# A change to a kernel

A Trainium2 kernel in raw Bass. Each change is traced through the code before it is run; then its result is given, and at the end why.

## The inputs

From the reference program:

~~~python
kernel_name = 'mk_conv_preact_d4_conv_nhwc128_r2_d8515e'
~~~

The reference program's inputs, by name, type and shape:

~~~text
x: float32 [1, 256, 256, 64]
L0_conv_Wa1: float32 [64, 16]
L0_conv_ba1: float32 [16]
L0_conv_Wa2: float32 [64, 16]
L0_conv_ba2: float32 [16]
L0_conv_Wb1: float32 [64, 16]
L0_conv_bb1: float32 [16]
L0_conv_Wb2: float32 [64, 16]
L0_conv_bb2: float32 [16]
L0_conv_ln2_g: float32 [16]
L0_conv_ln2_b: float32 [16]
L0_conv_Wg: float32 [64, 64]
L0_conv_bg: float32 [64]
L0_conv_Wz: float32 [16, 64]
L0_conv_bz: float32 [64]
L1_conv_mask: float32 [1, 256, 256]
L1_conv_pi_w: float32 [64, 64]
L1_conv_gi_w: float32 [64, 64]
L1_conv_pi_b: float32 [64]
L1_conv_gi_b: float32 [64]
L1_conv_po_w: float32 [64, 32]
L1_conv_go_w: float32 [64, 32]
L1_conv_po_b: float32 [64]
L1_conv_go_b: float32 [64]
L1_conv_ni_w: float32 [64]
L1_conv_ni_b: float32 [64]
L1_conv_no_w: float32 [32]
L1_conv_no_b: float32 [32]
L2_conv_norm_in_w: float32 [64]
L2_conv_norm_in_b: float32 [64]
L2_conv_g_in_w: float32 [128, 64]
L2_conv_p_in_w: float32 [128, 64]
L2_conv_g_out_w: float32 [64, 64]
L2_conv_norm_out_w: float32 [64]
L2_conv_norm_out_b: float32 [64]
L2_conv_p_out_w: float32 [64, 64]
L3_conv_src_mask: float32 [1, 256]
L3_conv_norm_scale: float32 [64]
L3_conv_norm_bias: float32 [64]
L3_conv_W_left: float32 [64, 64]
L3_conv_b_left: float32 [64]
L3_conv_W_right: float32 [64, 64]
L3_conv_b_right: float32 [64]
L3_conv_W_lgate: float32 [64, 64]
L3_conv_b_lgate: float32 [64]
L3_conv_W_rgate: float32 [64, 64]
L3_conv_b_rgate: float32 [64]
L3_conv_W_ogate: float32 [64, 64]
L3_conv_b_ogate: float32 [64]
L3_conv_out_norm_scale: float32 [64]
L3_conv_out_norm_bias: float32 [64]
L3_conv_W_out: float32 [64, 64]
L3_conv_b_out: float32 [64]
~~~

## The kernel

This version passes the check below. Parts that the changes do not touch are left out, as marked.

~~~python
from contextlib import ExitStack
import numpy as np
import concourse.bass as bass
from concourse import mybir
F32 = mybir.dt.float32
BF16 = mybir.dt.bfloat16
F32R = mybir.dt.float32r
ALU = mybir.AluOpType
ACT = mybir.ActivationFunctionType
ds = bass.ds
P = 128
N = 256
C = 64
HALF = N * N // 2
T = 512
NT = HALF // T
JP = 8
SETS = {1: 4, 2: 4, 4: 2}
PITCH = HALF + 1024
K_ID, K_C64, K_C32, K_C16, K_GRP, K_SUM, K_EPS5, K_EPS6, K_POW, K_SEL = (
# ... lines 21 to 24 left out
def constants():
# ... lines 26 to 28 left out
    for at, n in ((K_C64, 64), (K_C32, 32), (K_C16, 16)):
# ... lines 30 to 33 left out
    for use, at in SEL.items():
        nq, tiles = (1, JP) if use == "project" else (use, SETS[use])
        cz = C // nq
        for j in range(tiles):
            for part in range(3):
                for q in range(nq):
                    for h in range(2):
                        col = K_SEL + (at + j) * P + q * 2 * cz + h * cz
# ... lines 42 to 45 left out
def at_least(eng, sem, value):
    if not isinstance(value, int) or value > 0:
        eng.wait_ge(sem, value)
class Steps:
    def __init__(self, sem):
        self.sem, self.n = sem, 0
    def done(self, instruction):
        instruction.then_inc(self.sem, 1)
        self.n += 1
    def wait(self, eng):
# ... lines 56 to 82 stand in the diff
        self.spent = []
        def sb(name, shape, dt=F32):
            return ctx.enter_context(nc.sbuf_tensor(name, shape, dt))
        self.xT = sb("xT", [P, HALF])
        self.w = sb("w", [P, len(WEIGHTS), P])
# ... lines 88 to 105 stand in the diff
        self.gate_d = nc.dram_tensor("gate_rows", (P, PITCH), F32).ap()
        self.rstd_d = nc.dram_tensor("rstd_parts", (3, 2 * HALF), BF16).ap()
    def area(self, shape, at, dt=F32):
        n = int(np.prod(shape))
        words = n if dt == F32 else (n + 1) // 2
        ap = self.work[:, at:at + words]
        if dt != F32:
            ap = ap.bitcast(dt)
        if len(shape) == 2:
            ap = ap.rearrange("p (a b) -> p a b", a=shape[0])
        if len(shape) == 3:
            ap = ap.rearrange("p (a b c) -> p a b c", a=shape[0], b=shape[1])
        assert at + words <= self.work.shape[1], (shape, at)
        return ap, at + words
    def sems(self, phase, names):
        if not self.spent or self.spent[-1][0] != phase:
            if len(self.spent) >= 2:
                for s in self.spent[-2][1]:
                    self.nc.gpsimd.sem_clear(s)
            if len(self.spent) >= 3:
                for s in self.spent[-3][1]:
                    self.nc.release_semaphore(s)
            self.spent.append((phase, []))
        found = [self.nc.alloc_semaphore(f"{phase}_{n}") for n in names.split()]
        self.spent[-1][1].extend(found)
        return found
def weight_layout(ins):
    w = np.zeros((P, len(RAW), P), np.float32)
    def put(name, r, c, block):
        w[r:r + block.shape[0], SLOT[name], c:c + block.shape[1]] = block
    for h in range(2):
        for s in range(2):
            for k, ab in enumerate("ab"):
                put("w12", h * C, s * 64 + h * 32 + k * 16, ins[f"L0_conv_W{ab}{s + 1}"])
        put("wg", h * C, h * C, ins["L0_conv_Wg"])
        for q in range(4):
            put(f"wz{q}", q * 32 + h * 16, h * C, ins["L0_conv_Wz"])
        for name in ("gi", "pi"):
            put(name, h * C, h * C, ins[f"L1_conv_{name}_w"].T)
# ... lines 145 to 156 stand in the diff
    for s in range(2):
        for h in range(2):
            for k, ab in enumerate("ab"):
                v[s * 64 + h * 32 + k * 16:s * 64 + h * 32 + k * 16 + 16, VEC["b12"]] = ins[f"L0_conv_b{ab}{s + 1}"]
# ... lines 161 to 167 stand in the diff
    nc, ins, bank = core.nc, core.ins, core.bank
    consts, at = core.area([K_ALL], 0)
    zc_t, at = core.area([P], at)
    w = lambda name: core.w[:, SLOT[name], :]
    col = lambda name: core.vec[:, VEC[name]:VEC[name] + 1]
    def columns(names, first=0, last=None):
        at = SLOT[names[0]]
        return core.w[:, at + first:at + (last or len(names)), :].rearrange("p n m -> p (n m)")
    cuts = [(n, a, min(a + 4, len(f[0]))) for n, f in enumerate(FOLDS) for a in range(0, len(f[0]), 4)]
    with ExitStack() as ctx:
        landed, placed, zc_made, bias_mm, bias_sb, turned, scaled, centred, kept = core.sems(
            "prep", "landed placed zc_made bias_mm bias_sb turned scaled centred kept")
        block = ctx.enter_context(nc.Block())
        @block.sync
        def _(sp):
            sp.dma_start(core.w[:, 0:len(RAW), :], ins["weights"]).then_inc(landed, 16)
            sp.dma_start(core.vec[:, :], ins["vectors"]).then_inc(landed, 16)
        @block.tensor
# ... lines 186 to 192 stand in the diff
            for n, (f, first, last) in enumerate(cuts):
                names, centre = FOLDS[f][0], FOLDS[f][4]
                pe.wait_ge(scaled, f + 1)
                at_least(pe, kept, n - 3)
                pe.matmul(bank[2 + n % 4][:, 0:(last - first) * P], consts[:, centre:centre + P],
                          columns(names, first, last), start=True, stop=True).then_inc(centred, 1)
        @block.vector
        def _(dve):
            dve.wait_ge(landed, 48)
            dve.tensor_scalar(zc_t, consts[:, K_C64:K_C64 + P], col("out_norm_scale"), None,
                              ALU.mult).then_inc(zc_made, 1)
            dve.wait_ge(bias_mm, 1)
            for names, _, scale, _, _ in FOLDS:
                dve.tensor_scalar(columns(names), columns(names), col(scale), None, ALU.mult).then_inc(scaled, 1)
# ... lines 207 to 215 left out
        def _(act):
            act.dma_start(consts, ins["constants"]).then_inc(landed, 16)
            act.wait_ge(landed, 48)
            for dst, at, n in ((core.ident, K_ID, P), (core.c64, K_C64, P), (core.grp, K_GRP, P),
                               (core.summer, K_SUM, 2 * (JP - 1) + 32), (core.cols, K_EPS5, 3)):
                nc.scalar.copy(dst[:, :], consts[:, at:at + n]).then_inc(placed, 1)
# ... lines 222 to 229 left out
def enter(core):
    nc, bank = core.nc, core.bank
    KC = 8
    x = core.ins["x"].rearrange("a (h p) (n k) c -> (a n) p h k c", h=2, k=KC)
    loads = N // KC
    xin, at = core.area([4, 2 * KC * C], 0)
    xpix, at = core.area([4, KC * 2 * C], at)
    xT = core.xT[:, :].rearrange("q (p k) -> q p k", k=N)
    with ExitStack() as ctx:
        paired_v, paired_a, turned, kept, counted = core.sems("enter", "paired_v paired_a turned kept counted")
        landed = core.sems("enter", "in0 in1 in2 in3")
# ... lines 241 to 249 left out
        def pair(eng, copy, i, b):
            eng.wait_ge(landed[b], 32 * i + 32)
# ... lines 252 to 271 left out
        def _(pe):
            def turn(i, b):
                sem, value = pairs(i, b)
                pe.wait_ge(sem, value)
                for half in range(2):
                    at_least(pe, kept, 8 * i + 2 * b + half - 7)
                    for k in range(4):
                        at = (4 * half + k) * P
                        mm = pe.transpose(bank[2 * b + half][:, k * P:(k + 1) * P], xpix[:, b, at:at + P],
# ... lines 281 to 284 left out
        def _(dve):
            def count(i, b):
                for half in range(2):
                    t = 8 * i + 2 * b + half
                    dve.wait_ge(turned, t + 1)
                    dve.bn_stats(core.stats[:, ds(t, 1), :].rearrange("p a s -> p (a s)"),
                                 bank[2 * b + half][:, :]).then_inc(counted, 1)
# ... lines 292 to 300 left out
        def _(act):
            def keep(i, b):
                for half in range(2):
                    t = 8 * i + 2 * b + half
                    act.wait_ge(counted, t + 1)
                    nc.scalar.copy(xT[:, :, ds(4 * t, 4)],
                                   bank[2 * b + half][:, :].rearrange("q (k p) -> q p k", p=P)).then_inc(kept, 1)
# ... lines 308 to 315 left out
def fold_group_norm(core, layer):
    nc, bank = core.nc, core.bank
    f = core.fold
    mean_var, gmean, dev, spread, gvar, r, b = (f[:, 0:2], f[:, 2:3], f[:, 3:4], f[:, 4:5], f[:, 5:6], f[:, 6:7], f[:, 7:8])
    b12, bg, ub = f[:, 8:9], f[:, 9:10], f[:, 10:11]
    w = lambda name: core.w[:, SLOT[name], :]
    with ExitStack() as ctx:
        dve_s, pe_s, pow_s = core.sems(f"fold{layer}", "dve pe pow")
        block = ctx.enter_context(nc.Block())
        @block.vector
        def _(dve):
            step = Steps(dve_s)
# ... lines 328 to 330 left out
            step.wait(dve)
            step.done(dve.tensor_tensor(dev, mean_var[:, 0:1], gmean, ALU.subtract))
            step.wait(dve)
# ... lines 334 to 339 left out
            if layer == 0:
# ... lines 341 to 343 left out
                step.done(dve.tensor_tensor(b12, bank[2][:, 0:1], core.vec[:, VEC["b12"]:VEC["b12"] + 1], ALU.add))
                step.done(dve.tensor_tensor(bg, bank[3][:, 0:1], core.vec[:, VEC["bg"]:VEC["bg"] + 1], ALU.add))
            else:
                step.done(dve.tensor_scalar(w("center"), core.c64[:, :], r, None, ALU.mult))
                dve.wait_ge(pe_s, 3)
                step.done(dve.tensor_copy(ub, bank[2][:, 0:1]))
                names = PROJECTIONS[layer]
                raw = core.w[:, SLOT[names[0]]:SLOT[names[0]] + len(names), :]
                hi, lo = core.w_hi[:, 0:len(names), :], core.w_lo[:, 0:len(names), :]
                step.done(dve.tensor_scalar(hi, raw, r, None, ALU.mult))
# ... lines 354 to 359 stand in the diff
            pool.tensor_tensor(r, gvar, core.cols[:, 2:3], ALU.pow).then_inc(pow_s, 1)
        @block.tensor
        def _(pe):
            pe.wait_ge(dve_s, 1)
            pe.matmul(bank[0][:, 0:1], core.grp[:, :], mean_var[:, 0:1], start=True, stop=True).then_inc(pe_s, 1)
            pe.wait_ge(dve_s, 4)
# ... lines 366 to 373 left out
def project0(core, b12):
    nc, bank, xT = core.nc, core.bank, core.xT
    first, at = core.area([4, T], 0)
    prod, at = core.area([4, T], at)
    hid, at = core.area([4, T], at)
# ... lines 379 to 386 left out
    with ExitStack() as ctx:
        mm, one, two, act_s = core.sems("proj0", "mm one two act")
        stored = core.sems("proj0", "st0 st1 st2 st3")
        block = ctx.enter_context(nc.Block())
        @block.tensor
        def _(pe):
            def pair(p, b):
                for k in range(2):
                    t = 2 * p + k
                    at_least(pe, two, t - 3)
                    pe.matmul(bank[2 * (b % 2) + k][:, :], wst, xT[:, ds(t * T, T)], start=True,
                              stop=True).then_inc(mm, 1)
            each_pair(pe.Fori, pair)
        @block.scalar
        def _(act):
            def factors(p, b):
                for k in range(2):
                    t, f = 2 * p + k, 2 * (b % 2) + k
                    act.wait_ge(mm, t + 1)
                    at_least(act, two, t - 3)
                    nc.scalar.activation(first[0:64, f, :], bank[f][0:64, :], ACT.Identity,
                                         bias=b12[0:64, :]).then_inc(one, 1)
# ... lines 409 to 419 left out
        def _(dve):
            def pair(p, b):
                for k in range(2):
# ... lines 423 to 425 left out
                    dve.scalar_tensor_tensor(out=prod[64 * k:64 * k + 64, b, :], in0=bank[f][64:128, :],
                                             scalar=b12[64:128, :], in1=first[0:64, f, :], op0=ALU.add,
                                             op1=ALU.mult).then_inc(two, 1)
            each_pair(dve.Fori, pair)
        @block.sync
        def _(sp):
            with sp.Fori(0, NT // 8) as i:
                for b in range(4):
                    i_at = known(sp, i)
                    sp.wait_ge(act_s, 4 * i + b + 1)
                    for k in range(2):
                        sp.dma_start(dst[ds(i_at, 1), :, 2 * b + k, :].rearrange("a q t -> q (a t)"),
                                     hid[64 * k:64 * k + 64, b, :]).then_inc(stored[b], 16)
            for s in stored:
# ... lines 440 to 458 stand in the diff
    bias = lambda name: core.bias[:, BIAS[name]:BIAS[name] + 1]
    w_part = {name: (core.w_hi[:, n, :], core.w_lo[:, n, :]) for n, name in enumerate(PROJECTIONS[layer])}
# ... lines 461 to 467 stand in the diff
                body(g, g % 2, j)
        with loop(1, groups // 2 - 1) as i:
            for e in range(2):
                for j in range(JP):
                    body(2 * i + e, e, j)
        for g in range(groups - 2, groups):
            for j in range(JP):
                body(g, g % 2, j)
# ... lines 476 to 508 stand in the diff
                    factor(t + 2, g, e, j + 2)
# ... lines 510 to 531 stand in the diff
            slots(pe.Fori, tile)
        @block.scalar
        def _(act):
# ... lines 535 to 555 stand in the diff
                    act.wait_ge(gate_mm, NG * t + m + 1)
                    if m == 0:
# ... lines 558 to 608 stand in the diff
                    r = result(j, gate_of[m])
                    dve.scalar_tensor_tensor(out=r, in0=VB[(NV * j + m) % 2][:, :], scalar=bias(values[m]),
                                             in1=r, op0=ALU.add, op1=ALU.mult).then_inc(val_sb, 1)
                step = j - SUMMED
                if step in (0, 1) and within(g + 1, groups):
                    invert(g + 1, step)
                if step in (2, 3) and within(g + 1, groups):
# ... lines 616 to 621 stand in the diff
            split(0, 0, 1)
            normed(0, 0)
            normed(1, 1)
            slots(dve.Fori, tile)
        @block.sync
        def _(sp):
            with sp.Fori(0, NT // 4) as i:
                for k in range(4):
                    at = known(sp, (4 * i + k) * T)
                    sp.wait_ge(val_sb, i * (4 * NV) + NV * (k + 1))
                    for m in range(NG):
                        sp.dma_start(dsts[m][:, ds(at, T)], result(k, m)).then_inc(stored[k], 16)
            for s in stored:
                sp.wait_ge(s, 16 * NG * (NT // 4))
def make_mask(core, layer, mask):
    nc = core.nc
    with ExitStack() as ctx:
        landed, rep, made = core.sems(f"mask{layer}", "landed rep made")
        block = ctx.enter_context(nc.Block())
        if layer == 1:
            @block.sync
            def _(sp):
                sp.dma_start(mask, core.ins["L1_conv_mask"].rearrange("a (h p) k -> p (a h) k", h=2)).then_inc(landed, 16)
# ... lines 645 to 647 left out
        m2, at = core.area([P], 6000)
        m1, at = core.area([N], at)
        ones, at = core.area([P], at)
# ... lines 651 to 662 left out
        def _(dve):
# ... lines 664 to 668 left out
            for k in range(2):
                dve.tensor_scalar(mask[:, k, :], core.bank[1][:, 0:N], mcol[:, k:k + 1], None,
                                  ALU.mult).then_inc(made, 1)
def mix(core, layer, part, channels, rows, offsets, turns, z_row, cz, mask, sums):
    nc, bank = core.nc, core.bank
    z0, s1, s2 = sums
    at = 4 * 2 * N
    ab, at = core.area([8, 2 * N], at)
    tt, at = core.area([4, 2 * N], at)
    zs, at = core.area([2, 2 * N], at)
    dev, at = core.area([4, 2 * N], at)
# ... lines 680 to 683 left out
    TB = [[bank[0], bank[1]], [bank[2], bank[3]]]
    ZB = [bank[4], bank[5]]
    with ExitStack() as ctx:
        (masked_a, masked_b, turn_mm, ta_sb, tb_sb, z_mm, z_sb, dev_sb, sq_sb, s1_sb, s2_sb, begun,
         s2_zero) = core.sems(f"mix{layer}{part}", "masked_a masked_b turn_mm ta_sb tb_sb z_mm z_sb dev_sb sq_sb "
# ... lines 689 to 723 left out
        def _(pe):
# ... lines 725 to 729 left out
            def turn(c, b):
                for o in range(2):
                    if turns[o]:
# ... lines 733 to 735 left out
                        for kk in range(2):
                            for r in range(2):
                                mm = pe.transpose(TB[o][b % 2][:, kk * N + r * P:kk * N + r * P + P],
                                                  x[:, r, kk * P:kk * P + P], core.ident[:, :])
                        mm.then_inc(turn_mm, 1)
            def product(c, b):
                for o in range(2):
                    if turns[o]:
                        pe.wait_ge(t_sb[o], c + 1)
                    else:
                        ready(c, b, o)
                at_least(pe, z_sb, c - 1)
                a, x = operand(0, b), operand(1, b)
                for r in range(2):
                    for kk in range(2):
                        mm = pe.matmul(ZB[b % 2][:, r * N:r * N + N], a[:, kk, r * P:r * P + P], x[:, kk, :],
                                       start=(kk == 0), stop=(kk == 1))
                mm.then_inc(z_mm, 1)
# ... lines 754 to 760 left out
        def _(act):
# ... lines 762 to 771 left out
            def square(c, b):
                act.wait_ge(s1_sb, c + 1)
                nc.scalar.activation(dev[:, b, :], dev[:, b, :], ACT.Square).then_inc(sq_sb, 1)
# ... lines 775 to 826 left out
        def _(pool):
            def mask_a(c, b):
                if mask is not None:
                    pool.wait_ge(landed[b], (c - b) * 8 + 32)
                    pool.tensor_tensor(loaded(0, b), loaded(0, b), mask.rearrange("p h k -> p (h k)"),
                                       ALU.mult).then_inc(masked_a, 1)
            def squares(c, b):
                pool.wait_ge(sq_sb, c + 1)
                at_least(pool, s2_sb, c)
                pool.tensor_tensor(s2, s2, dev[:, b, :], ALU.add).then_inc(s2_sb, 1)
# ... lines 837 to 849 left out
def fold_sums(core, layer, cz, sums):
    nc = core.nc
    z0, s1, s2 = sums
    at = 4 * 2 * N
    mean, at = core.area([2 * N], at)
    var, at = core.area([2 * N], at)
    rec, at = core.area([2 * N], at)
    parts, at = core.area([3, 2 * N], at, BF16)
    eps = core.cols[:, 1:2] if layer == 3 else core.cols[:, 0:1]
    with ExitStack() as ctx:
        dve_s, root, stored = core.sems(f"var{layer}", "dve root stored")
        block = ctx.enter_context(nc.Block())
        @block.vector
        def _(dve):
            step = Steps(dve_s)
            def then(ins):
                step.done(ins)
                step.wait(dve)
# ... lines 868 to 878 left out
        def _(act):
            act.wait_ge(dve_s, 4)
            nc.scalar.activation(mean, var, ACT.Sqrt, bias=eps).then_inc(root, 1)
# ... lines 882 to 888 left out
def finish(core, layer, nq, bg):
    nc, bank, xT = core.nc, core.bank, core.xT
    cz = C // nq
    J = SETS[nq]
    sets = NT // nq
    groups = sets // J
    out_w = {0: [f"wz{q}" for q in range(4)], 1: ["po0", "po1"], 2: ["pout"], 3: ["wout"]}[layer]
    stored_gate = layer >= 2
    FAC, GB, OB = [bank[0], bank[1]], [bank[2], bank[3]], bank[4:8]
    z, at = core.area([2, J, T], 0)
# ... lines 899 to 905 stand in the diff
    out_b = vec("b_out") if layer == 3 else bias(out_w[0])
    gate_b = bg if layer == 0 else bias("go0") if layer == 1 else None
    z_loads = 4 * nq
    def each_set(loop, body):
        for g in range(2):
            for j in range(J):
# ... lines 912 to 925 left out
        at = j * nq + q - n
# ... lines 927 to 933 left out
    def ring(j, q, n):
        return (j * nq + q) % n
    with ExitStack() as ctx:
        fac_mm, zn_sb, gate_mm, gate_sb, out_mm, term_sb, x_sb, stat_sb, cen_mm, cen_sb, zeroed = core.sems(
            f"fin{layer}", "fac_mm zn_sb gate_mm gate_sb out_mm term_sb x_sb stat_sb cen_mm cen_sb zeroed")
        landed = core.sems(f"fin{layer}", "in0 in1")
        gates_in = core.sems(f"fin{layer}", "gate0 gate1")
        block = ctx.enter_context(nc.Block())
        @block.sync
        def _(sp):
            def load(g, e):
# ... lines 945 to 947 left out
                for q in range(nq):
                    sp.dma_start(z[q * 2 * cz:(q + 1) * 2 * cz, e, :, :].rearrange("p j t -> p (j t)"),
                                 core.z_d[0:2 * cz, ds(column[q], J * T)]).then_inc(landed[e], 16)
                    for n in range(3):
                        r = 32 * n + q * 2 * J
                        src = core.rstd_d[n:n + 1, :].rearrange("a (h s t) -> s (a h) t", h=2, t=T)
                        sp.dma_start(parts[r:r + 2 * J, e, :], src[ds(tile[q], J), :, :]).then_inc(landed[e], 16)
                if stored_gate:
                    at_least(sp, cen_sb if layer == 3 else term_sb, J * (g - 1))
                    sp.dma_start(gate[:, e, :, :].rearrange("p j t -> p (j t)"),
                                 core.gate_d[:, ds(column[0], J * T)]).then_inc(gates_in[e], 16)
            sp.wait_ge(zeroed, 1)
# ... lines 960 to 965 left out
        def _(pe):
            def factor(g, e, j):
# ... lines 968 to 970 left out
                pe.matmul(FAC[j % 2][:, :], core.sel[:, SEL[nq] + j, :], parts[:, e, :], start=True,
                          stop=True).then_inc(fac_mm, 1)
            def gate_product(g, j, q, name, moving):
                at_least(pe, gate_sb, number(g, j, q) - 1)
                pe.matmul(GB[q % 2][:, :], w(name), moving, start=True, stop=True).then_inc(gate_mm, 1)
            def out_product(g, j, q, moving):
                at_least(pe, x_sb if layer == 3 else term_sb, number(g, j, q) - 3)
                pe.matmul(OB[ring(j, q, 4)][:, :], w(out_w[q]), moving, start=True, stop=True).then_inc(out_mm, 1)
# ... lines 979 to 981 left out
            def one_set(g, e, j):
# ... lines 983 to 985 left out
                if layer == 3:
                    pe.wait_ge(zn_sb, g * J + j + 1)
                    at_least(pe, cen_sb, g * J + j - 1)
                    pe.matmul(GB[j % 2][:, :], w("zc"), zn[:, j % 2, :], start=True, stop=True).then_inc(cen_mm, 1)
# ... lines 990 to 1006 left out
        if not stored_gate:
            @block.scalar
            def _(act):
                def one_set(g, e, j):
                    for q in range(nq):
                        t = number(g, j, q)
                        act.wait_ge(gate_mm, t + 1)
                        at_least(act, term_sb, t - 3)
                        nc.scalar.activation(gate[:, ring(j, q, 4), :], GB[q % 2][:, :], ACT.Sigmoid,
                                             bias=gate_b).then_inc(gate_sb, 1)
                each_set(act.Fori, one_set)
        if layer < 3:
            @block.gpsimd
            def _(pool):
                def one_set(g, e, j):
# ... lines 1022 to 1028 stand in the diff
            def statistics(g, j, q):
                t = number(g, j, q)
                dve.wait_ge(x_sb, t + 1)
                dve.bn_stats(core.stats[:, ds(t, 1), :].rearrange("p a s -> p (a s)"),
                             xT[:, columns(g, j, q)]).then_inc(stat_sb, 1)
            def normed(g, e, j):
                s = g * J + j
                if j == 0:
                    dve.wait_ge(landed[e], 8 * z_loads * (g - e) + 16 * z_loads)
                dve.wait_ge(fac_mm, s + 1)
                at_least(dve, out_mm if layer < 3 else cen_mm, nq * (s - 1))
                dve.tensor_tensor(zn[:, j % 2, :], FAC[j % 2][:, :], z[:, e, j, :], ALU.mult).then_inc(zn_sb, 1)
            def gate_of(g, e, j, q):
# ... lines 1042 to 1045 left out
                dve.wait_ge(gate_sb, number(g, j, q) + 1)
                return gate[:, ring(j, q, 4), :]
            def gated(g, e, j):
                dve.wait_ge(cen_mm, g * J + j + 1)
                at_least(dve, out_mm, g * J + j - 1)
                dve.scalar_tensor_tensor(out=term[:, j % 2, :], in0=GB[j % 2][:, :], scalar=vec("out_norm_bias"),
                                         in1=gate_of(g, e, j, 0), op0=ALU.add, op1=ALU.mult).then_inc(cen_sb, 1)
            def residual(g, j):
                x = xT[:, columns(g, j, 0)]
                dve.wait_ge(out_mm, g * J + j + 1)
                dve.scalar_tensor_tensor(out=x, in0=OB[j % 4][:, :], scalar=out_b, in1=x, op0=ALU.add,
                                         op1=ALU.add).then_inc(x_sb, 1)
            def one_set(g, e, j):
                ahead = later(g, e, j, 1)
                if ahead:
                    normed(*ahead)
                if layer == 3:
                    gated(g, e, j)
                    before = earlier(g, j, 0, 2)
                    if before:
                        residual(before[0], before[1])
                    return
                for q in range(nq):
# ... lines 1069 to 1076 stand in the diff
                        statistics(*before)
            dve.memset(parts, 0.0).then_inc(zeroed, 1)
            normed(0, 0, 0)
            each_set(dve.Fori, one_set)
            for n in (2, 1):
                g, j, q = earlier(groups, 0, 0, n)
# ... lines 1083 to 1086 left out
def leave(core):
    nc, bank = core.nc, core.bank
    KC = 8
    dst = core.out.rearrange("a (h p) (n k) c -> (a n) p h k c", h=2, k=KC)
    stores = N // KC
    res, at = core.area([4, 2 * KC * C], 0)
    xT = core.xT[:, :].rearrange("q (p k) -> q p k", k=N)
# ... lines 1094 to 1099 left out
    with ExitStack() as ctx:
        turned, kept_a, kept_v = core.sems("leave", "turned kept_a kept_v")
        stored = core.sems("leave", "st0 st1 st2 st3")
# ... lines 1103 to 1105 left out
        def _(pe):
            for n in range(stores):
                for half in range(2):
                    at_least(pe, kept[half], n - 3)
                    for k in range(4):
                        mm = pe.transpose(bank[2 * (n % 4) + half][:, k * P:(k + 1) * P],
                                          xT[:, :, n * KC + 4 * half + k], core.ident[:, :])
                    mm.then_inc(turned, 1)
        def keep(half, eng, copy):
            def one(n, b):
                eng.wait_ge(turned, 2 * n + half + 1)
                at_least(eng, stored[b], 8 * (n - b))
                to = res[:, b, :].rearrange("p (h k c) -> p h k c", h=2, k=KC)
                copy(to[:, :, 4 * half:4 * half + 4, :],
                     bank[2 * b + half][:, :].rearrange("p (k h c) -> p h k c", k=4, h=2)).then_inc(kept[half], 1)
# ... lines 1121 to 1128 left out
        def _(sp):
            with sp.Fori(0, stores // 4) as i:
                for b in range(4):
# ... lines 1132 to 1134 left out
                    for h in range(2):
                        sp.dma_start(dst[ds(at, 1), :, h, :, :].rearrange("a p k c -> p (a k c)"),
                                     res[:, b, h * KC * C:(h + 1) * KC * C]).then_inc(stored[b], 16)
            for s in stored:
                sp.wait_ge(s, 8 * stores)
def build(nc, ins, out):
    with ExitStack() as ctx:
        core = Core(nc, ctx, ins, out)
        sums = [core.area([2 * N], n * 2 * N)[0] for n in range(3)]
        mask, _ = core.area([2, N], 3 * 2 * N)
        rows = lambda first, n: core.hid_d[first:first + n, 0:HALF]
# ... lines 1146 to 1149 left out
        mix(core, 0, 0, 16, (rows(0, 64), rows(0, 64)), (0, 16), (True, False), 0, 16, None, sums)
        fold_sums(core, 0, 16, sums)
        finish(core, 0, 4, bg)
        _, _, ub, gmean = fold_group_norm(core, 1)
        project(core, 1, ["gi"], ["pi"], ub, gmean)
        make_mask(core, 1, mask)
        mix(core, 1, 0, 16, (rows(0, P), rows(0, P)), (0, 16), (True, True), 0, 32, mask, sums)
        mix(core, 1, 1, 16, (rows(0, P), rows(0, P)), (32, 48), (False, False), 16, 32, mask, sums)
# ... lines 1158 to 1171 stand in the diff
def kernel(**inputs):
    import concourse.bacc as bacc
    from concourse.bass_utils import run_bass_kernel_spmd
    nc = bacc.Bacc("TRN2", target_bir_lowering=False, num_devices=1)
    arrays, ins = {}, {}
    inputs = {name: np.asarray(a) for name, a in inputs.items()}
    used = {name: inputs[name] for name in ("x", "L1_conv_mask", "L3_conv_src_mask")}
    for name, a in {**used, "weights": weight_layout(inputs), "vectors": vector_layout(inputs),
# ... lines 1180 to 1182 left out
        ins[name] = nc.dram_tensor(f"in_{name}", a.shape, mybir.dt.from_np(a.dtype), kind="ExternalInput").ap()
# ... lines 1184 to 1187 left out
~~~

## The check

Each version is built for the chip and then run in the instruction-level simulator with its race detector on. The run must end, and the outputs must be finite and agree with the reference within bounds. A version can fail by a data race, a semaphore race, a deadlock, NaN or inf, wrong values, a read of memory that it has not written, or a refusal by the build. The simulator fills memory that was never written with NaN and refuses most reads of bytes that still belong to an earlier tile.

## Change 1, to the kernel above

~~~diff
--- before.py
+++ after.py
@@ -56,27 +56,28 @@
         at_least(eng, self.sem, self.n)
 RAW = (["w12", "wg"] + [f"wz{q}" for q in range(4)]
        + ["gi", "pi", "po0", "po1", "go0", "go1"]
-       + ["gl", "gr", "gate", "pl", "pr", "pout"]
-       + ["lg", "rg", "og", "left", "right", "wout"])
+       + ["g2", "p2", "go2", "pout"]
+       + ["g3", "p3", "go3", "wout"])
 WEIGHTS = RAW + ["zc"]
 SLOT = {name: n for n, name in enumerate(WEIGHTS)}
 SLOT["center"] = SLOT["w12"]
 VECTORS = ["b12", "bg", "bz", "ln2_g", "ln2_b",
            "pi_b", "gi_b", "po_b", "go_b", "ni_w", "ni_b", "no_w", "no_b",
            "norm_in_w", "norm_in_b", "norm_out_w", "norm_out_b",
-           "norm_scale", "norm_bias", "b_left", "b_right", "b_lgate", "b_rgate", "b_ogate",
+           "norm_scale", "norm_bias", "b_gates", "b_values", "b_ogate",
            "out_norm_scale", "out_norm_bias", "b_out"]
 VEC = {name: n for n, name in enumerate(VECTORS)}
 FOLDS = [([f"wz{q}" for q in range(4)], ["bz"] * 4, "ln2_g", "ln2_b", K_C16),
          (["gi", "pi"], ["gi_b", "pi_b"], "ni_w", "ni_b", K_C64),
          (["po0", "po1", "go0", "go1"], ["po_b", "po_b", "go_b", "go_b"], "no_w", "no_b", K_C32),
-         (["gl", "gr", "gate", "pl", "pr"], [None] * 5, "norm_in_w", "norm_in_b", K_C64),
+         (["g2", "p2", "go2"], [None] * 3, "norm_in_w", "norm_in_b", K_C64),
          (["pout"], [None], "norm_out_w", "norm_out_b", K_C64),
-         (["lg", "rg", "og", "left", "right"], ["b_lgate", "b_rgate", "b_ogate", "b_left", "b_right"],
-          "norm_scale", "norm_bias", K_C64)]
+         (["g3", "p3", "go3"], ["b_gates", "b_values", "b_ogate"], "norm_scale", "norm_bias", K_C64)]
 FOLDED = [(name, b, f[3]) for f in FOLDS for name, b in zip(f[0], f[1])]
 BIAS = {name: n for n, (name, _, _) in enumerate(FOLDED)}
-PROJECTIONS = {1: ["gi", "pi"], 2: ["gl", "gr", "gate", "pl", "pr"], 3: ["lg", "rg", "og", "left", "right"]}
+PROJECTIONS = {1: ["gi", "pi"], 2: ["g2", "p2"], 3: ["g3", "p3"]}
+OUTPUT_GATE = {2: "go2", 3: "go3"}
+STACKED = ["g2", "p2", "g3", "p3"]
 class Core:
     def __init__(self, nc, ctx, ins, out):
         self.nc, self.ins, self.out = nc, ins, out
@@ -88,18 +89,19 @@
         self.ident = sb("ident", [P, P])
         self.c64 = sb("c64", [P, P])
         self.grp = sb("grp", [P, P])
-        self.summer = sb("summer", [P, 2 * (JP - 1) + 32])
+        self.summer = sb("summer", [P, 2 * (JP - 1) + 32], F32R)
         self.cols = sb("cols", [P, 3])
         self.sel = sb("sel", [P, NSEL, P], BF16)
         self.vec = sb("vec", [P, len(VECTORS)])
         self.bias = sb("bias", [P, len(FOLDED)])
         self.stats = sb("stats", [P, NT, 6])
         self.fold = sb("fold", [P, 16])
-        self.w_hi = sb("w_hi", [P, 5, P], F32R)
-        self.w_lo = sb("w_lo", [P, 5, P], F32R)
-        self.h_hi = sb("h_hi", [P, 2, T], F32R)
-        self.h_lo = sb("h_lo", [P, 2, T], F32R)
-        self.work = sb("work", [P, 11776])
+        self.w_hi = sb("w_hi", [P, 2, P], F32R)
+        self.w_lo = sb("w_lo", [P, 2, P], F32R)
+        self.h_parts = sb("h_parts", [P, 2, 2, T], F32R)
+        self.sq_hi = sb("sq_hi", [P, 2, T], F32R)
+        self.sq_lo = sb("sq_lo", [P, T], F32R)
+        self.work = sb("work", [P, 11264])
         self.bank = [ctx.enter_context(nc.psum_tensor(f"bank{n}", [P, T], F32)) for n in range(8)]
         self.hid_d = nc.dram_tensor("hidden_rows", (2 * P, PITCH), F32).ap()
         self.z_d = nc.dram_tensor("z_rows", (P, PITCH), F32).ap()
@@ -145,12 +147,12 @@
         for name in ("po", "go"):
             for q in range(2):
                 put(f"{name}{q}", q * 64 + h * 32, h * C, ins[f"L1_conv_{name}_w"].T)
-        for name, raw, at in (("gl", "g_in_w", 0), ("gr", "g_in_w", C), ("pl", "p_in_w", 0), ("pr", "p_in_w", C),
-                              ("gate", "g_out_w", 0), ("pout", "p_out_w", 0)):
-            put(name, h * C, h * C, ins[f"L2_conv_{raw}"][at:at + C, :].T)
-        for name, raw in (("lg", "lgate"), ("rg", "rgate"), ("og", "ogate"), ("left", "left"), ("right", "right"),
-                          ("wout", "out")):
-            put(name, h * C, h * C, ins[f"L3_conv_W_{raw}"])
+        for name, raw, at in (("g2", "g_in_w", 0), ("p2", "p_in_w", 0), ("go2", "g_out_w", h * C),
+                              ("pout", "p_out_w", h * C)):
+            put(name, h * C, at, ins[f"L2_conv_{raw}"].T)
+        for name, raw, at in (("g3", "lgate", 0), ("g3", "rgate", C), ("p3", "left", 0), ("p3", "right", C),
+                              ("go3", "ogate", h * C), ("wout", "out", h * C)):
+            put(name, h * C, at, ins[f"L3_conv_W_{raw}"])
     return w
 def vector_layout(ins):
     v = np.zeros((P, len(VECTORS)), np.float32)
@@ -161,7 +163,8 @@
     layer = {**dict.fromkeys(VECTORS[1:5], "L0"), **dict.fromkeys(VECTORS[5:13], "L1"),
              **dict.fromkeys(VECTORS[13:17], "L2"), **dict.fromkeys(VECTORS[17:], "L3")}
     for name, l in layer.items():
-        raw = ins[f"{l}_conv_{name}"]
+        sides = {"b_gates": ("b_lgate", "b_rgate"), "b_values": ("b_left", "b_right")}.get(name, (name,))
+        raw = np.concatenate([ins[f"{l}_conv_{side}"] for side in sides])
         v[:, VEC[name]] = np.tile(raw, P // raw.shape[0])
     return v
 def load_weights(core):
@@ -186,7 +189,8 @@
         def _(pe):
             pe.wait_ge(landed, 48)
             for n, (name, _, shift) in enumerate(FOLDED):
-                mm = pe.matmul(bank[0][:, n:n + 1], w(name), col(shift), start=True, stop=True)
+                rows = slice(0, C if name in STACKED else P)
+                mm = pe.matmul(bank[0][:, n:n + 1], w(name)[rows, :], col(shift)[rows, :], start=True, stop=True)
             mm.then_inc(bias_mm, 1)
             pe.wait_ge(zc_made, 1)
             pe.transpose(bank[1][:, 0:P], zc_t, consts[:, K_ID:K_ID + P]).then_inc(turned, 1)
@@ -354,6 +358,9 @@
                 step.wait(dve)
                 step.done(dve.scalar_tensor_tensor(out=lo, in0=raw, scalar=r, in1=hi.bitcast(F32), op0=ALU.mult,
                                                    op1=ALU.subtract))
+                if layer in OUTPUT_GATE:
+                    name = OUTPUT_GATE[layer]
+                    step.done(dve.tensor_scalar(w(name), w(name), r, None, ALU.mult))
         @block.gpsimd
         def _(pool):
             pool.wait_ge(dve_s, 5)
@@ -440,19 +447,21 @@
                 sp.wait_ge(s, 32 * (NT // 8))
 def project(core, layer, gates, values, ub, gmean):
     nc, bank, xT = core.nc, core.bank, core.xT
+    stacked = layer >= 2
     NG, NV = len(gates), len(values)
-    AHEAD = JP + 7
-    SUMMED = (2 * JP - AHEAD) % JP
+    AHEAD = 2 * JP
+    SUMMED = 1
     SPLIT = 6
+    PARTS = 2 if stacked else 1
+    HS = 4 if stacked else 2
     U, STAT, FAC, GB, VB = [bank[0], bank[1]], bank[2], bank[3], [bank[4], bank[5]], [bank[6], bank[7]]
     sq, at = core.area([2, T], 0)
-    h, at = core.area([2, T], at)
-    sd, at = core.area([T], at)
-    rec, at = core.area([T], at)
-    rest, at = core.area([T], at)
+    h, at = core.area([HS, T], at)
+    rows, at = core.area([T], at)
+    rec, rest, sd = (rows[32 * n:32 * n + 32, :] for n in range(3))
     parts, at = core.area([2, T], at, BF16)
     res, at = core.area([4, NG * T], at)
-    hi, lo = core.h_hi, core.h_lo
+    h_parts, sq_hi, sq_lo = core.h_parts, core.sq_hi, core.sq_lo
     groups = NT // JP
     eps = core.cols[0:32, 1:2] if layer == 3 else core.cols[0:32, 0:1]
     w = lambda name: core.w[:, SLOT[name], :]
@@ -461,7 +470,7 @@
     of_gate = {0: 0, NG - 1: NV - 1}
     gate_of = [0, NG - 1][:NV]
     result = lambda j, m: res[:, j % 4, m * T:m * T + T]
-    dsts = [core.hid_d[of_gate[m] * P:(of_gate[m] + 1) * P, :] if m in of_gate else core.gate_d for m in range(NG)]
+    dsts = ([core.hid_d[0:P, :], core.gate_d, core.hid_d[P:2 * P, :]] if stacked else [core.hid_d[0:P, :]])
     def slots(loop, body):
         for g in range(2):
             for j in range(JP):
@@ -476,33 +485,44 @@
     def within(t, n=NT):
         return not isinstance(t, int) or t < n
     with ExitStack() as ctx:
-        (u_mm, sq_sb, sum_mm, sd_sb, split_s, fac_mm, h_sb, hi_sb, lo_sb, gate_mm, val_mm, gate_sb, val_sb,
-         zeroed) = core.sems(f"proj{layer}", "u_mm sq_sb sum_mm sd_sb split fac_mm h_sb hi_sb lo_sb gate_mm val_mm "
-                             "gate_sb val_sb zeroed")
+        (u_mm, sq_sb, sq_hi_sb, sq_lo_sb, sum_mm, sd_sb, split_s, fac_mm, h_sb, hi_sb, lo_sb, gate_mm, val_mm,
+         gate_sb, val_sb, zeroed) = core.sems(f"proj{layer}", "u_mm sq_sb sq_hi_sb sq_lo_sb sum_mm sd_sb split fac_mm "
+                                              "h_sb hi_sb lo_sb gate_mm val_mm gate_sb val_sb zeroed")
         stored = core.sems(f"proj{layer}", "st0 st1 st2 st3")
         block = ctx.enter_context(nc.Block())
+        def low_square(eng, t, j):
+            eng.wait_ge(sq_hi_sb, t + 1)
+            at_least(eng, sum_mm, t)
+            eng.tensor_tensor(sq_lo[:, :], sq[:, j % 2, :], sq_hi[:, j % 2, :].bitcast(F32),
+                              ALU.subtract).then_inc(sq_lo_sb, 1)
         @block.tensor
         def _(pe):
             def centre(t, j):
                 at_least(pe, sq_sb, t - 1)
                 pe.matmul(U[j % 2][:, :], w("center"), xT[:, ds(t * T, T)], start=True, stop=True).then_inc(u_mm, 1)
             def mean_square(t, g, j):
-                pe.wait_ge(sq_sb, t + 1)
+                pe.wait_ge(sq_lo_sb, t + 1)
                 if j == 0:
                     at_least(pe, sd_sb, g)
-                pe.matmul(STAT[0:32, :], core.summer[:, 2 * (JP - 1 - j):2 * (JP - 1 - j) + 32], sq[:, j % 2, :],
-                          start=(j == 0), stop=(j == JP - 1)).then_inc(sum_mm, 1)
+                window = core.summer[:, 2 * (JP - 1 - j):2 * (JP - 1 - j) + 32]
+                pe.matmul(STAT[0:32, :], window, sq_hi[:, j % 2, :], start=(j == 0), stop=False)
+                pe.matmul(STAT[0:32, :], window, sq_lo[:, :], start=False, stop=(j == JP - 1)).then_inc(sum_mm, 1)
             def factor(t, g, e, j):
                 if j == 0:
                     pe.wait_ge(split_s, SPLIT * (g + 1))
                 at_least(pe, h_sb, t)
                 pe.matmul(FAC[:, :], core.sel[:, SEL["project"] + j, :], parts[:, e, :], start=True,
                           stop=True).then_inc(fac_mm, 1)
-            def product(out, name, j):
+            def product(out, name, half, j):
                 w_hi, w_lo = w_part[name]
-                pe.matmul(out, w_hi, hi[:, j % 2, :], start=True, stop=False)
-                pe.matmul(out, w_lo, hi[:, j % 2, :], start=False, stop=False)
-                return pe.matmul(out, w_hi, lo[:, j % 2, :], start=False, stop=True)
+                if stacked:
+                    x = h_parts[:, j % 2, half, :]
+                    pe.matmul(out, w_hi, x, start=True, stop=False)
+                    return pe.matmul(out, w_lo, x, start=False, stop=True)
+                hi, lo = h_parts[:, j % 2, 0, :], h_parts[:, j % 2, 1, :]
+                pe.matmul(out, w_hi, hi, start=True, stop=False)
+                pe.matmul(out, w_lo, hi, start=False, stop=False)
+                return pe.matmul(out, w_hi, lo, start=False, stop=True)
             def tile(g, e, j):
                 t = g * JP + j
                 if j < JP - 2:
@@ -510,22 +530,25 @@
                 elif within(g + 1, groups):
                     factor(t + 2, g + 1, 1 - e, j + 2 - JP)
                 if within(t + AHEAD):
-                    centre(t + AHEAD, j + AHEAD)
-                if within(t + AHEAD - 1):
-                    mean_square(t + AHEAD - 1, g + (j + AHEAD - 1) // JP, (j + AHEAD - 1) % JP)
-                pe.wait_ge(lo_sb, t + 1)
+                    centre(t + AHEAD, j)
+                if within(t + AHEAD - 2):
+                    mean_square(t + AHEAD - 2, g + 1 + (j > 1), (j - 2) % JP)
+                pe.wait_ge(lo_sb, PARTS * (t + 1))
                 for m in range(NG):
                     n = NG * t + m
                     at_least(pe, gate_sb, n - 1)
-                    product(GB[(NG * j + m) % 2][:, :], gates[m], j).then_inc(gate_mm, 1)
+                    out = GB[(NG * j + m) % 2][:, :]
                     if m in of_gate:
                         v = of_gate[m]
+                        product(out, gates[m], v, j).then_inc(gate_mm, 1)
                         at_least(pe, val_sb, NV * t + v - 1)
-                        product(VB[(NV * j + v) % 2][:, :], values[v], j).then_inc(val_mm, 1)
+                        product(VB[(NV * j + v) % 2][:, :], values[v], v, j).then_inc(val_mm, 1)
+                    else:
+                        pe.matmul(out, w(gates[m]), h[:, j % HS, :], start=True, stop=True).then_inc(gate_mm, 1)
             for t in range(AHEAD):
                 centre(t, t)
-                if t:
-                    mean_square(t - 1, (t - 1) // JP, (t - 1) % JP)
+                if t > 1:
+                    mean_square(t - 2, (t - 2) // JP, (t - 2) % JP)
             pe.wait_ge(zeroed, 1)
             factor(0, 0, 0, 0)
             factor(1, 0, 0, 1)
@@ -535,21 +558,30 @@
             def high(t, j):
                 act.wait_ge(h_sb, t + 1)
                 at_least(act, val_mm, NV * (t - 1))
-                nc.scalar.copy(hi[:, j % 2, :], h[:, j % 2, :]).then_inc(hi_sb, 1)
+                if stacked:
+                    for half in range(2):
+                        r = slice(half * C, half * C + C)
+                        nc.scalar.copy(h_parts[r, j % 2, half, :], h[r, j % HS, :]).then_inc(hi_sb, 1)
+                else:
+                    nc.scalar.copy(h_parts[:, j % 2, 0, :], h[:, j % HS, :]).then_inc(hi_sb, 1)
             def square(t, j):
                 act.wait_ge(u_mm, t + 1)
+                at_least(act, sq_lo_sb, t - 1)
+                nc.scalar.activation(sq[:, j % 2, :], U[j % 2][:, :], ACT.Square, bias=ub).then_inc(sq_sb, 1)
+            def high_square(t, j):
+                act.wait_ge(sq_sb, t + 1)
                 at_least(act, sum_mm, t - 1)
-                nc.scalar.activation(sq[:, j % 2, :], U[j % 2][:, :], ACT.Square, bias=ub).then_inc(sq_sb, 1)
+                nc.scalar.copy(sq_hi[:, j % 2, :], sq[:, j % 2, :]).then_inc(sq_hi_sb, 1)
             def root(g):
                 act.wait_ge(sum_mm, JP * g + JP)
                 at_least(act, split_s, SPLIT * (g - 1) + 2)
-                nc.scalar.activation(sd[0:32, :], STAT[0:32, :], ACT.Sqrt, bias=eps).then_inc(sd_sb, 1)
+                nc.scalar.activation(sd, STAT[0:32, :], ACT.Sqrt, bias=eps).then_inc(sd_sb, 1)
             def tile(g, e, j):
                 t = g * JP + j
                 if within(t + 1):
                     high(t + 1, j + 1)
                 if within(t + AHEAD):
-                    square(t + AHEAD, j + AHEAD)
+                    square(t + AHEAD, j)
                 if j == SUMMED and within(g + 1, groups):
                     root(g + 1)
                 for m in range(NG):
@@ -558,51 +590,73 @@
                         at_least(act, stored[j % 4], 16 * NG * (2 * g + j // 4))
                     nc.scalar.activation(result(j, m), GB[(NG * j + m) % 2][:, :],
                                          ACT.Sigmoid, bias=bias(gates[m])).then_inc(gate_sb, 1)
+                    if m == 0 and within(t + AHEAD):
+                        high_square(t + AHEAD, j)
             for t in range(AHEAD):
                 square(t, t)
-                if t == JP:
+                high_square(t, t)
+                if t == JP + 1:
                     root(0)
             high(0, 0)
             slots(act.Fori, tile)
         @block.gpsimd
         def _(pool):
-            def low(t, b):
-                pool.wait_ge(hi_sb, t + 1)
-                at_least(pool, val_mm, NV * (t - 1))
-                pool.tensor_tensor(lo[:, b, :], h[:, b, :], hi[:, b, :].bitcast(F32), ALU.subtract).then_inc(lo_sb, 1)
-            for b in range(2):
-                low(b, b)
-            with pool.Fori(1, NT // 2) as i:
-                for b in range(2):
-                    low(2 * i + b, b)
+            def low(t, j):
+                for n in range(PARTS):
+                    pool.wait_ge(hi_sb, PARTS * t + n + 1)
+                    if n == 0:
+                        at_least(pool, val_mm, NV * (t - 1))
+                    if stacked:
+                        r, to = slice(n * C, n * C + C), slice((1 - n) * C, (1 - n) * C + C)
+                        out, hi = h_parts[to, j % 2, n, :], h_parts[r, j % 2, n, :]
+                    else:
+                        r = slice(0, P)
+                        out, hi = h_parts[:, j % 2, 1, :], h_parts[:, j % 2, 0, :]
+                    pool.tensor_tensor(out, h[r, j % HS, :], hi.bitcast(F32), ALU.subtract).then_inc(lo_sb, 1)
+            def tile(g, e, j):
+                t = g * JP + j
+                if within(t + 1):
+                    low(t + 1, j + 1)
+                if not stacked and within(t + AHEAD - 1):
+                    low_square(pool, t + AHEAD - 1, j + 1)
+            if not stacked:
+                for t in range(AHEAD - 1):
+                    low_square(pool, t, t)
+            low(0, 0)
+            slots(pool.Fori, tile)
         @block.vector
         def _(dve):
             def invert(g, half):
                 dve.wait_ge(sd_sb, g + 1)
                 k = slice(half * T // 2, (half + 1) * T // 2)
-                dve.reciprocal(rec[0:32, k], sd[0:32, k]).then_inc(split_s, 1)
+                dve.reciprocal(rec[:, k], sd[:, k]).then_inc(split_s, 1)
             def split(g, e, part):
                 a, b, c = (parts[32 * n:32 * n + 32, e, :] for n in range(3))
                 if part == 0:
                     dve.wait_ge(split_s, SPLIT * g + 2)
                     at_least(dve, fac_mm, JP * (g - 1))
-                    dve.tensor_copy(a, rec[0:32, :]).then_inc(split_s, 1)
+                    dve.tensor_copy(a, rec).then_inc(split_s, 1)
                     dve.wait_ge(split_s, SPLIT * g + 3)
-                    dve.tensor_tensor(rest[32:64, :], rec[0:32, :], a, ALU.subtract).then_inc(split_s, 1)
+                    dve.tensor_tensor(rest, rec, a, ALU.subtract).then_inc(split_s, 1)
                 else:
                     dve.wait_ge(split_s, SPLIT * g + 4)
-                    dve.tensor_copy(b, rest[32:64, :]).then_inc(split_s, 1)
+                    dve.tensor_copy(b, rest).then_inc(split_s, 1)
                     dve.wait_ge(split_s, SPLIT * g + 5)
-                    dve.tensor_tensor(c, rest[32:64, :], b, ALU.subtract).then_inc(split_s, 1)
+                    dve.tensor_tensor(c, rest, b, ALU.subtract).then_inc(split_s, 1)
             def normed(t, j):
                 dve.wait_ge(fac_mm, t + 1)
-                at_least(dve, lo_sb, t - 1)
-                dve.scalar_tensor_tensor(out=h[:, j % 2, :], in0=xT[:, ds(t * T, T)], scalar=gmean,
+                if stacked:
+                    at_least(dve, gate_mm, NG * (t - 3))
+                else:
+                    at_least(dve, lo_sb, t - 1)
+                dve.scalar_tensor_tensor(out=h[:, j % HS, :], in0=xT[:, ds(t * T, T)], scalar=gmean,
                                          in1=FAC[:, :], op0=ALU.subtract, op1=ALU.mult).then_inc(h_sb, 1)
             def tile(g, e, j):
                 t = g * JP + j
                 if within(t + 2):
-                    normed(t + 2, j)
+                    normed(t + 2, j + 2)
+                if stacked and within(t + AHEAD - 1):
+                    low_square(dve, t + AHEAD - 1, j + 1)
                 for m in range(NV):
                     dve.wait_ge(val_mm, NV * t + m + 1)
                     dve.wait_ge(gate_sb, NG * t + gate_of[m] + 1)
@@ -616,6 +670,9 @@
                     split(g + 1, 1 - e, step - 2)
             dve.memset(parts, 0.0).then_inc(zeroed, 1)
             dve.wait_ge(zeroed, 1)
+            if stacked:
+                for t in range(AHEAD - 1):
+                    low_square(dve, t, t)
             invert(0, 0)
             invert(0, 1)
             split(0, 0, 0)
@@ -899,7 +956,8 @@
     gate, at = core.area([2, J, T] if stored_gate else [4, T], at)
     parts, at = core.area([2, T], at, BF16)
     zn, at = core.area([2, T], at)
-    term, at = core.area([2 if layer == 3 else 4, T], at)
+    TERMS = 2 if stored_gate else 4
+    term, at = core.area([TERMS, T], at)
     w = lambda name: core.w[:, SLOT[name], :]
     bias = lambda name: core.bias[:, BIAS[name]:BIAS[name] + 1]
     vec = lambda name: core.vec[:, VEC[name]:VEC[name] + 1]
@@ -1022,7 +1080,7 @@
                     for q in range(nq):
                         x = xT[:, columns(g, j, q)]
                         pool.wait_ge(term_sb, number(g, j, q) + 1)
-                        pool.tensor_tensor(x, x, term[:, ring(j, q, 4), :], ALU.add).then_inc(x_sb, 1)
+                        pool.tensor_tensor(x, x, term[:, ring(j, q, TERMS), :], ALU.add).then_inc(x_sb, 1)
                 each_set(pool.Fori, one_set)
         @block.vector
         def _(dve):
@@ -1069,8 +1127,8 @@
                     t = number(g, j, q)
                     gt = gate_of(g, e, j, q)
                     dve.wait_ge(out_mm, t + 1)
-                    at_least(dve, x_sb, t - 3)
-                    dve.scalar_tensor_tensor(out=term[:, ring(j, q, 4), :], in0=OB[ring(j, q, 4)][:, :],
+                    at_least(dve, x_sb, t - TERMS + 1)
+                    dve.scalar_tensor_tensor(out=term[:, ring(j, q, TERMS), :], in0=OB[ring(j, q, 4)][:, :],
                                              scalar=out_b, in1=gt, op0=ALU.add, op1=ALU.mult).then_inc(term_sb, 1)
                     before = earlier(g, j, q, 2)
                     if before:
@@ -1158,14 +1216,14 @@
         fold_sums(core, 1, 32, sums)
         finish(core, 1, 2, None)
         _, _, ub, gmean = fold_group_norm(core, 2)
-        project(core, 2, ["gl", "gate", "gr"], ["pl", "pr"], ub, gmean)
-        mix(core, 2, 0, 64, (rows(0, P), rows(P, P)), (0, 0), (True, True), 0, 64, None, sums)
+        project(core, 2, ["g2", OUTPUT_GATE[2], "g2"], ["p2", "p2"], ub, gmean)
+        mix(core, 2, 0, 64, (rows(0, 2 * P), rows(0, 2 * P)), (0, C), (True, True), 0, 64, None, sums)
         fold_sums(core, 2, 64, sums)
         finish(core, 2, 1, None)
         _, _, ub, gmean = fold_group_norm(core, 3)
-        project(core, 3, ["lg", "og", "rg"], ["left", "right"], ub, gmean)
+        project(core, 3, ["g3", OUTPUT_GATE[3], "g3"], ["p3", "p3"], ub, gmean)
         make_mask(core, 3, mask)
-        mix(core, 3, 0, 64, (rows(0, P), rows(P, P)), (0, 0), (False, False), 0, 64, mask, sums)
+        mix(core, 3, 0, 64, (rows(0, 2 * P), rows(0, 2 * P)), (0, C), (False, False), 0, 64, mask, sums)
         fold_sums(core, 3, 64, sums)
         finish(core, 3, 1, None)
         leave(core)
~~~

### Trace

1. Hunks, in order.
   - Weights become `g2/p2/go2`, `g3/p3/go3`; VECTORS, FOLDS and PROJECTIONS follow.
   - SBUF: `summer` is F32R; `w_hi`/`w_lo` shrink to 2 slots; `h_parts`, `sq_hi`, `sq_lo` are new; `work` is 11264 words.
   - `weight_layout` and `vector_layout` are refilled; the bias matmul uses 64 rows for stacked names.
   - `fold_group_norm` scales the output gate by `r`.
   - `project`: AHEAD 16, SUMMED 1, squares split high/low, new `sq_hi_sb` and `sq_lo_sb`, `h` 4 slots when stacked, `rec/rest/sd` in one area.
   - `finish`: TERMS 2 when the gate is stored. `build`: new row views and offsets.

2. Space. `project` stacked: sq 1024 + h 2048 + rows 512 + parts 512 + res 4·1536 = 10240 words. `finish` layer 2 was 4096+4096+512+1024+2048 = 11776, now 10752. `mix` ends `dev` at 2048+4096+2048+1024+2048 = 11264, exactly the new size; lines 680 to 683 are not printed. The old 11776 is explained by `finish`, so nothing printed exceeds the area. Tensor bytes per partition: sq parts +6144, w parts −3072, `work` −2048, four fewer weight slots −2048: a net decrease.

3. Do stacked weights compute the right product? `put(name, h * C, at, ...)` places [64,128] at rows 0 and 64, both sides in the columns. ACT writes the high part of half n to rows of half n in `h_parts[.., n, :]`; Pool writes its low part to the other 64 rows, `to`. One 128-row matmul with `w_hi` gives Whi(hi+lo), and `w_lo` adds Wlo(hi+lo), for half n. Both row groups of each slot are written before use. Output rows are left 0..63, right 64..127, matching `b_gates` as lgate then rgate. `go2` and `pout` remain block diagonal at column h·C.

4. Bias and fold. With duplicated rows, a 128-row sum would count the shift twice; `rows = slice(0, C if name in STACKED else P)` stops that. The slots g2,p2,go2 are contiguous, so `columns(names)` covers them; 3 names make one cut. The w parts cover only `["g2","p2"]`; the gate gets `w(name) * r` in place, by rows, which are its input channels. The new op is last in the DVE list, so PE and Pool thresholds on `dve_s` keep their meaning.

5. DRAM layout. m=0 stores half 0 to rows 0..127, m=2 half 1 to 128..255, m=1 to `gate_d`. `rows(0, 2 * P)` with offsets (0, C) thus means half stride 128 and side offset 64. Layer 1 already uses one 128-row view with offsets, though the loading lines of `mix` are omitted. The printed forms are consistent.

6. Does the prologue hang? PE: centre 0, centre 1, then centre(t) waits `sq_sb` t−1 and mean_square(t−2) waits `sq_lo_sb` t−1. ACT: square(2) waits `sq_lo_sb` 1; high_square(2) waits `sum_mm` 1. At t=9 root(0) waits `sum_mm` 8, supplied by mean_square(7), which PE issues just after centre(9). mean_square(8) at PE t=10 waits `sd_sb` 1, from root(0). low_square(14) needs `sq_hi_sb` 15 and `sum_mm` 14; mean_square(13) is PE's last prologue trip. high_square(15) also needs 14. Only then does DVE invert, and `SPLIT` gets its six increments. It drains.

7. Middle trip t, stacked. PE: factor(t+2), centre(t+16), mean_square(t+14), which needs low_square(t+14) from DVE tile t−1. That needs high_square(t+14) from ACT tile t−2 and `sum_mm` t+14 from PE tile t−1. ACT square(t+16) needs `sq_lo_sb` t+15, also from DVE tile t−1. high_square(t+16) follows gate 0 and needs `sum_mm` t+15, issued by PE before that gate. No cycle. In layer 1 Pool runs low(t+1) and then low_square(t+15), with the same precedence.

8. Group arithmetic: j<2 gives t+14 = 8(g+1)+j+6; otherwise 8(g+2)+j−2, matching `g + 1 + (j > 1)` and `(j - 2) % JP`. root(1) at j=1 waits `sum_mm` 16; PE's tile 1 issues mean_square(15), and tile 2's start waits `sd_sb` 2. inversion runs at j=1,2 and splits at j=3,4, before factor needs them at j=6.

9. Last trips. NT=64, groups 8. The dynamic loop reaches g=5, j=7, t=47: t+16 = 63, in range. Group 6 is an integer: centre stops, low_square(63) runs at t=48, mean_square 62 and 63 at t=48, 49; root(7) waits 64 at t=49. Counts close exactly.

10. Reuse of buffers.
   - `sq`: square(t) waits low_square(t−2); the ACT read in high_square precedes that through `sq_hi_sb`.
   - `sq_hi`: high_square(t) waits `sum_mm` t−1, after both readers of t−2.
   - `sq_lo`, one slot: low_square(t) waits `sum_mm` t. The increment is on the second matmul, and the Trainium skill (TensorE) states matmuls complete in program order.
   - `h`, four slots: normed(t+2) waits `gate_mm` 3(t−1), so all gates of t−2 are done, after PE's wait for both low parts.
   - `h_parts`: high and low wait `val_mm` 2(t−1); the last product of a tile is a value.
   - `sd`: root(g) waits `split_s` 6(g−1)+2, after both inversions.

11. PSUM: STAT's accumulation stays in bank 2; root reads after `sum_mm` 8g+8, and the next start waits `sd_sb`. Starts elsewhere are in other banks, so the Trainium skill's (PSUM) bank-wide clearing by a first matmul does not touch it.

12. Operand legality. rec, rest and sd start at 0, 32, 64. rest = rec − a has inputs both at 0; c = rest − b both at 32; Pool's low has both inputs in `r`. That satisfies the Trainium skill's (VectorE) rule for two SBUF inputs. Outputs on other partitions already occur on DVE in `project0`; for Pool's `to` and ACT's sd at 64 the skill does not say they are refused. F32R operands `summer`, `sq_hi`, `sq_lo` are all written as F32R, and both sides of each matmul agree.

13. TERMS: layer 2 waits `x_sb` t−1, so Pool has finished t−2 in the same slot; ring(j,q,2) with J=4 stays consistent across sets. Pool only needs `term_sb`, so it drains.

14. Weighing: no race, hang or wrong index appears. The riskiest new access is Pool's cross-half write into `h_parts`, ordered by `at_least(pool, val_mm, NV * (t - 1))` and read after `pe.wait_ge(lo_sb, PARTS * (t + 1))`. The residue is builder acceptance of that operand and the unprinted `mix` loads. The forecast is a pass.

Verdict before the run: it passes the check (chance of passing: 82 in 100).

### Result

The version passed the check.

## Why change 1 passed

A near version deadlocked:

~~~text
DeadlockException: Deadlock detected!
simulate(): machine quiescent with 52 timeline(s) still parked — deadlock:
  core 0 I-21525: parked on SemWait { wait: SyncWait { sync_type: semaphore, id: 183, ant_name: Some("proj1_val_sb"), wait_mode: sem_ge_reg, wait_value: None, wait_reg: Some("SP_tmp_6238") }, receive_overhead_ns: 0 }
  core 0 I-3686: parked on SemWait { wait: SyncWait { sync_type: semaphore, id: 174, ant_name: Some("proj1_sd_sb"), wait_mode: sem_ge_imm, wait_value: Some(1), wait_reg: None }, receive_overhead_ns: 29 }
~~~

From that version to this one:

~~~diff
--- before.py
+++ after.py
@@ -596,5 +596,5 @@
                 square(t, t)
                 high_square(t, t)
-                if t == JP + 2:
+                if t == JP + 1:
                     root(0)
             high(0, 0)
@@ -1222,5 +1222,5 @@
         finish(core, 2, 1, None)
         _, _, ub, gmean = fold_group_norm(core, 3)
-        project(core, 3, ["g3", "go3", "g3"], ["p3", "p3"], ub, gmean)
+        project(core, 3, ["g3", OUTPUT_GATE[3], "g3"], ["p3", "p3"], ub, gmean)
         make_mask(core, 3, mask)
         mix(core, 3, 0, 64, (rows(0, 2 * P), rows(0, 2 * P)), (0, C), (False, False), 0, 64, mask, sums)
~~~

The easiest place to break was the prologue of `project`, where ACT must place `root(0)` among the squares it issues. PE's `mean_square(8)` begins a new group (`j == 0`), so `at_least(pe, sd_sb, g)` makes it wait for `sd_sb` 1, which only `root(0)` increments. `high_square(t)` carries `at_least(act, sum_mm, t - 1)`, so `high_square(10)` waits for `sum_mm` 9, which only `mean_square(8)` gives. `root(0)` must therefore stand before `high_square(10)` on ACT's stream.

`if t == JP + 1:` puts it right after `high_square(9)`. That one needs `sum_mm` 8, as `root(0)` itself does, and `mean_square(7)` supplies it with no wait on `sd_sb`.

The near version had `if t == JP + 2:`, so ACT met `high_square(10)` first and the ring closed. Its message shows `I-3686` parked on `proj1_sd_sb` for 1: by the wait, either PE before `mean_square(8)` or DVE in `invert(0, 0)`, which in layer 1 waits for the same value; only `root(0)` frees either of them. `I-21525`, on `proj1_val_sb` with a register named `SP_tmp_6238`, is likely the store queue starved downstream. ACT's own wait is not among the lines printed. The rule comes from the code. The other differing line, `OUTPUT_GATE[3]` for `"go3"`, names the same weight.

The trace in hindsight. Step 6 decided it: it placed `root(0)` at t=9 with `sum_mm` 8 and gave `mean_square(8)` its wait on `sd_sb` 1. It did not add that `high_square(10)` needs `sum_mm` 9, the reason one trip later would hang.

Step 6 is false in "Only then does DVE invert" for layer 1. There `low_square` runs on Pool, so DVE waits only for `zeroed` and then `sd_sb` 1, and may invert while ACT is still in its prologue. The words hold for the stacked layers.

The pass settles in the simulator the doubts of step 12, Pool's cross-half output and `sd` at partition 64. It also settles steps 2 and 5, which leaned on left-out lines of `mix`. Nothing here was run on a chip.

To carry over. When a prologue adds a producer that waits on a matmul count, check that the step releasing the next accumulation group is issued before the first producer whose wait needs a matmul of that group.
